# A change to a kernel

A Trainium2 kernel in raw Bass. Each change is traced through the code before it is run; then its result is given, and at the end why.

## The inputs

From the reference program:

~~~python
kernel_name = 'mk_decoder_postln_d2_seqx_r8_3a3897'
~~~

The reference program's inputs, by name, type and shape:

~~~text
x: float32 [32, 128, 128]
ctx_1024: float32 [32, 77, 128]
mask_Bx1x1xS2_if1: int32 [32, 1, 1, 77]
L0_attn_w_q: float32 [16, 64, 128]
L0_attn_w_k: float32 [16, 64, 128]
L0_attn_w_v: float32 [16, 64, 128]
L0_attn_w_o: float32 [128, 1024]
L0_xattn_Wq: float32 [128, 128]
L0_xattn_bq: float32 [128]
L0_xattn_Wk: float32 [128, 128]
L0_xattn_bk: float32 [128]
L0_xattn_Wv: float32 [128, 128]
L0_xattn_bv: float32 [128]
L0_xattn_Wo: float32 [128, 128]
L0_xattn_bo: float32 [128]
L0_xattn_w1: float32 [64, 3]
L0_xattn_b1: float32 [64]
L0_xattn_w2: float32 [64, 64]
L0_xattn_b2: float32 [64]
L0_xattn_w3: float32 [1, 64]
L0_xattn_b3: float32 [1]
L0_ffn_router_w: float32 [8, 128]
L0_ffn_expert_weights: float32 [8, 128, 128]
L1_attn_in_proj_w: float32 [512, 128]
L1_attn_conv_w: float32 [256, 1, 4]
L1_attn_conv_b: float32 [256]
L1_attn_x_proj_w: float32 [96, 256]
L1_attn_dt_proj_w: float32 [256, 64]
L1_attn_dt_proj_b: float32 [256]
L1_attn_A_log: float32 [256, 16]
L1_attn_D: float32 [256]
L1_attn_out_proj_w: float32 [128, 256]
L1_xattn_Wv: float32 [8, 8]
L1_xattn_Wk: float32 [8, 8]
L1_xattn_Wq: float32 [8, 8]
L1_xattn_Wo: float32 [128, 128]
L1_xattn_bo: float32 [128]
L1_ffn_gate_w: float32 [8, 128]
L1_ffn_w1: float32 [8, 128, 128]
L1_ffn_b1: float32 [8, 128]
L1_ffn_w2: float32 [8, 128, 128]
L1_ffn_b2: float32 [8, 128]
L1_ffn_w3: float32 [8, 128, 128]
L1_ffn_b3: float32 [8, 128]
L1_ffn_sw1: float32 [256, 128]
L1_ffn_sw2: float32 [256, 128]
L1_ffn_sw3: float32 [128, 256]
~~~

## The kernel

This version passes the check below. Parts that the changes do not touch are left out, as marked.

~~~python
from contextlib import ExitStack
import concourse.bass as bass
from concourse import mybir
F32 = mybir.dt.float32
BF16 = mybir.dt.bfloat16
I32 = mybir.dt.int32
ALU = mybir.AluOpType
ACT = mybir.ActivationFunctionType
X = mybir.AxisListType.X
P = 128
B = 32
G = 4
NG = B // G
W = G * P
SC = 77
# ... lines 16 to 18 left out
E = 8
DI, NS, DR, KC = 256, 16, 64, 4
# ... lines 21 to 28 left out
def tail_dve_variance(c, dve, n):
    dve.wait_ge(c.xs_loaded, (n + 1) * 16)
    dve.tensor_tensor(c.resid[:, :, :], c.y_bank[:, :].rearrange("p (j d) -> p j d", j=G), c.xs[:, :, :],
                      ALU.add).then_inc(c.resid_done, 1)
# ... lines 33 to 39 left out
    dve.tensor_scalar(c.var_eps[:, :], c.meanvar[:, :, 1], EPS, None, ALU.add).then_inc(c.var_done, 1)
def tail_dve_norm(c, dve, n):
# ... lines 42 to 45 left out
    for j in range(G):
        last = dve.tensor_scalar(c.ys[:, j, :], c.resid[:, j, :], c.meanvar[:, j, 0:1], c.rstd[:, j:j + 1],
                                 ALU.subtract, ALU.mult)
# ... lines 49 to 60 left out
        last = pe.transpose(bank[:, j * P:(j + 1) * P], c.ys[:, j, :], c.w["ident"][:, :])
    last.then_inc(c.y_transposed, 1)
def tail_act(c, act, n, bank):
# ... lines 64 to 67 left out
    act.activation(c.yTs[:, :], bank[:, :], ACT.Copy).then_inc(c.yT_copied, 1)
# ... lines 69 to 76 left out
def store_x(c, sp, n, g, target, target_T):
    sp.wait_ge(c.y_normed, n + 1)
    sp.dma_start(target[:, bass.ds(g * G, G), :], c.ys[:, :, :]).then_inc(c.y_stored, 16)
    if target_T is not None:
# ... lines 81 to 115 left out
def causal_attention(c, nc, stage):
# ... lines 117 to 141 left out
    with nc.Block() as block:
# ... lines 143 to 151 left out
        def _(pe):
# ... lines 153 to 205 left out
            def project_out(g, half):
                j = half // 2
                pe.wait_ge(outT_copied, g * (G * 2) + (half + 3))
                if half == 0:
                    pe.wait_ge(c.resid_done, g + n0 + 1)
                for m in range(4):
                    hp = 4 * (half % 2) + m
                    last = pe.matmul(c.y_bank[:, j * P:(j + 1) * P], heads_outT[:, half % 2, m, :],
                                     c.w["a_wo"][:, hp, :], start=(hp == 0), stop=(hp == 7))
                last.then_inc(outT_used, 1)
            with pe.Fori(0, NG) as g:
                project(g, 0, range(CH))
                for s in range(G * NQ + 5):
# ... lines 219 to 226 left out
                    if s >= 6 and s % 2 == 0:
                        project_out(g, (s - 6) // 2)
                tail_pe(c, pe, g + n0, outT_bank[0])
        @block.scalar
        def _(act):
            def copy_projection(g, j, chunks):
                for ch in chunks:
# ... lines 234 to 240 left out
                    src = proj_bank[ch % 2]
                    if ch < 4:
                        dst = (qT, kT)[ch // 2][:, r, 4 * (ch % 2):4 * (ch % 2) + 4, :]
                        act.activation(dst, src[:, :].rearrange("p (m t) -> p m t", m=4), ACT.Copy)\
                            .then_inc(proj_copied, 1)
                    else:
                        dst = v[:, r, 8 * (ch - 4):8 * (ch - 3), :]
                        act.activation(dst, src[:, :].rearrange("p (h d) -> p h d", h=8), ACT.Copy)\
                            .then_inc(proj_copied, 1)
            def exp(g, q):
                act.wait_ge(scores_shifted, g * (G * NQ) + (q + 1 + 2))
                act.activation(probs[:, q % 4, :, :], probs[:, q % 4, :, :], ACT.Exp, scale=float(AD) ** -0.5)\
                    .then_inc(probs_done, 1)
            def copy_probsT(g, q):
                act.wait_ge(transposed, g * (G * NQ) + (q + 1 + 4))
                act.wait_ge(pv_done, g * (G * NQ) + (q - 1 + 8))
                act.activation(probsT[:, q % 2, :, :], probsT_bank[:, :].rearrange("p (m t) -> p m t", m=4),
                               ACT.Copy).then_inc(probsT_copied, 1)
            def copy_outT(g, half):
                act.wait_ge(pv_done, g * (G * NQ) + (2 * half + 2 + 8))
                act.wait_ge(outT_used, g * (G * 2) + (half + 1))
                act.activation(heads_outT[:, half % 2, :, :], outT_bank[half % 2][:, :].rearrange("p (m t) -> p m t", m=4),
                               ACT.Copy).then_inc(outT_copied, 1)
# ... lines 264 to 277 left out
        def _(dve):
            def shift(g, q):
# ... lines 280 to 282 left out
                src = score_bank[q % 2][:, :].rearrange("p (m t) -> p m t", m=4)
                dve.tensor_reduce(row_max[:, q % 2, :], src, X, ALU.max)
                dve.drain()
                dve.tensor_tensor(probs[:, q % 4, :, :], src,
                                  row_max[:, q % 2, :].unsqueeze(2).broadcast_to([P, 4, P]),
                                  ALU.subtract).then_inc(scores_shifted, 1)
            def normalise(g, q):
                dve.wait_ge(probs_done, g * (G * NQ) + (q + 1))
                dve.tensor_reduce(row_sum[:, q % 2, :], probs[:, q % 4, :, :], X, ALU.add)
# ... lines 292 to 294 left out
                dve.tensor_tensor(probs[:, q % 4, :, :], probs[:, q % 4, :, :],
                                  row_inv[:, q % 2, :].unsqueeze(2).broadcast_to([P, 4, P]),
                                  ALU.mult).then_inc(normed, 1)
# ... lines 298 to 307 left out
def cross_attention(c, nc, stage):
# ... lines 309 to 311 left out
    NC = 4
    HC = XH // NC
# ... lines 314 to 338 left out
    ring_done, ring_free = sem(pre + "ring_done"), sem(pre + "ring_free")
# ... lines 340 to 345 left out
    if tempered:
        SCALE = XD ** -0.5
# ... lines 348 to 361 left out
    else:
        SCALE = float(P) ** -0.5
# ... lines 364 to 389 left out
    with nc.Block() as block:
# ... lines 391 to 396 left out
        def _(pool):
            def spread_keys(g, j):
                if j == 0:
                    pool.wait_ge(ring_free, k_free[0])
                pool.wait_ge(scores_done, g * G + (j + 1))
                pool.tensor_tensor(keys[:, j, :, :], k_sb[:, j, :].unsqueeze(1).broadcast_to([P, HC, SC]),
                                   own_head, ALU.mult).then_inc(keys_done, 1)
            def spread_values(g, j):
                block = v_spread[0:SC, j, :, :]
                own = bass.AP(block.tensor, block.offset, [block.ap[0], [HC * QF, NC], [QF + XD, HC], [1, XD]])
                src = v_sb[0:SC, j * P:(j + 1) * P].rearrange("p (q m d) -> p q m d", q=NC, m=HC)
                pool.wait_ge(pv_done, (g * G + (j + 1)) * NC)
                pool.tensor_tensor(own, src, v_bias[0:SC, :].rearrange("p (q m d) -> p q m d", q=NC, m=HC),
                                   ALU.add).then_inc(v_spread_done, 1)
            def scale(b, j):
# ... lines 412 to 414 left out
                pool.tensor_tensor(probs[:, j, :, :], raw[:, j, :, :],
                                   inv_t[:, j, :].unsqueeze(2).broadcast_to([P, XH, SC]),
                                   ALU.mult).then_inc(scaled, 1)
            def normalise(b, j):
                pool.wait_ge(sum_inverted, b * G + (j + 1))
                inverse = row_inv[:, j, :].unsqueeze(2).broadcast_to([P, XH, SC])
                pool.tensor_tensor(probs[:, j, :, :], probs[:, j, :, :], inverse, ALU.mult).then_inc(normed, 1)
            k_free = [None]
            def ahead(g, b, tail, base):
                if g is not None:
# ... lines 425 to 427 left out
                if tail is not None:
                    tail_pool(c, pool, tail + n0)
                if b is not None:
                    if tempered:
                        scale(b, 0)
                        scale(b, 1)
                    normalise(b, 0)
            def middle(g, b, base):
                if b is not None:
                    for j in range(1, G):
                        if tempered and j + 1 < G:
                            scale(b, j + 1)
                        normalise(b, j)
                if g is not None:
                    pool.wait_ge(ring_free, base + 2)
# ... lines 443 to 453 left out
        def _(pe):
            def entry(number):
                pe.wait_ge(ring_free, number + 1)
            def scores(g, j, base_q):
                if j == 0:
                    if tempered:
                        pe.wait_ge(ring_free, base_q + 3)
# ... lines 461 to 464 left out
                for q in range(NC):
                    out = score_banks[:, q, :, :]
                    if not tempered:
                        bias = key_bias[:, bass.ds(g * G + j, 1), :].broadcast_to([P, HC, SC])
                        pe.matmul(out, c.ident16[:, :], bias, start=True, stop=False)
# ... lines 470 to 492 left out
            def ahead(g, b, tail, base):
                if g is not None:
                    project(g, base)
                    scores(g, 0, base)
                if tail is not None:
                    tail_pe(c, pe, tail + n0, c.y_bank)
            def temperature_layer(g, k, base, order):
# ... lines 500 to 506 left out
                else:
                    pe.wait_ge(ring_free, base + order.index(f"mlp{k - 1}") + 3)
                    rows, weight, source = ((64, w["w1"], feats), (P, w["w2"], hidden1), (P, w["w3"], hidden2))[k - 1]
                    last = pe.matmul(out[0:rows, 0:G * XH], weight[:, :], source[:, :], start=True, stop=True)
# ... lines 511 to 521 left out
            def times_v(b, u, base, order):
# ... lines 523 to 526 left out
                pe.wait_ge(ring_free, base + (order.index(f"chunk{u}") + 3))
# ... lines 528 to 531 left out
            def project_out(b, j):
                pe.wait_ge(outT_copied, b * G + (j + 2))
                if j == 0:
                    pe.wait_ge(c.resid_done, b + n0 + 1)
                    if not c.last:
                        pe.wait_ge(c.yT_copied, b + n0 + 1)
                y = c.y_bank[:, j * P:(j + 1) * P]
                pe.matmul(y, heads_outT[:, j % 2, :], w["wo"][:, :], start=True, stop=False)
                pe.matmul(y, c.w["ones_row"][:, :], w["bo"][:, :], start=False, stop=True).then_inc(out_done, 1)
            def middle(g, b, base):
                order = middle_entries(g is not None, b is not None)
                for t in range(T + 3):
                    if g is not None and t in SCORES_AT:
# ... lines 545 to 547 left out
                    if b is not None:
# ... lines 549 to 552 left out
                        if t >= 6 and (t - 6) % NC == 0:
                            project_out(b, (t - 6) // NC)
# ... lines 555 to 561 left out
        def _(act):
            def first_exp(g, j):
                act.wait_ge(shift_done, g * G + (j + 2))
                act.wait_ge(sums_done, g * G + (j + 1))
                for power in (1, 2):
                    act.activation(exp1[:, j % 2, power - 1, :, :], raw[:, j, :, :], ACT.Exp,
                                   scale=power * SCALE).then_inc(exp1_done, 1)
            def exp(b, j):
                if tempered:
                    act.wait_ge(scaled, b * G + (j + 5))
                    act.activation(probs[:, j, :, :], probs[:, j, :, :], ACT.Exp, scale=0.5).then_inc(probs_done, 1)
                else:
                    act.wait_ge(shift_done, b * G + (j + 2))
                    act.wait_ge(pv_done, (b * G + (j + 1)) * NC)
                    act.activation(probs[:, j, :, :], raw[:, j, :, :], ACT.Exp, scale=SCALE).then_inc(probs_done, 1)
            def copy_queries(g, source, base):
                act.wait_ge(scores_done, g * G + 4)
                bias = w["bq"] if tempered else None
                for q in range(NC):
                    rows = slice(q * QF, (q + 1) * QF)
                    last = act.activation(q_quad[rows, q, :], source[rows, :], ACT.Identity,
                                          bias=bias[rows, 0:1] if tempered else 0.0)
                return last
            def ahead(g, b, tail, base):
                if g is not None:
# ... lines 587 to 589 left out
                    for i, name in enumerate(A_ENTRIES):
                        src = ring_bank[i % 2]
                        act.wait_ge(ring_done, base + (i + 1))
                        if name == "q":
                            act.activation(qT[:, :], src[:, :], ACT.Identity, bias=w["bq"][:, 0:1])
                            last = copy_queries(g, src, base)
                        elif name == "v":
                            act.wait_ge(v_spread_done, g * G + 1)
                            last = act.activation(v_sb[0:SC, :], src[0:SC, :], ACT.Copy)
                        else:
# ... lines 600 to 602 left out
                            last = act.activation(
                                k_sb[:, part:part + js, :], src[:, 0:js * SC].rearrange("p (j t) -> p j t", j=js),
                                ACT.Identity, bias=w["bk"][:, 0:1] if tempered else 0.0)
                        last.then_inc(ring_free, 1)
                if b is not None:
                    exp(b, 0)
                    exp(b, 1)
                if g is not None and tempered:
                    first_exp(g, 0)
                if tail is not None:
                    tail_act(c, act, tail + n0, c.y_bank)
            def temperature_layer(g, k, base, order):
                number = order.index(f"mlp{k}")
                src = ring_bank[number % 2]
                act.wait_ge(ring_done, base + (number + 1))
                out, rows, func, bias = ((feats, 3, ACT.Identity, w["feat_bias"]), (hidden1, 64, ACT.Gelu, w["b1"]),
                                         (hidden2, 64, ACT.Gelu, w["b2"]), (log_t, P, ACT.Identity, w["b3"]))[k]
                act.activation(out[:, :], src[0:rows, 0:G * XH], func, bias=bias[:, 0:1]).then_inc(ring_free, 1)
                if k == 3:
                    act.wait_ge(clipped, g + 1)
                    act.wait_ge(scaled, g * G + 4)
                    act.activation(inv_t[:, :, :].rearrange("p j h -> p (j h)"), clip_t[:, :], ACT.Exp, scale=-1.0)\
                        .then_inc(inv_t_ready, 1)
            def copy_chunk(b, u, base, order):
# ... lines 627 to 629 left out
                act.activation(probsT[0:SC, u % 2, :, :],
                               ring_bank[number % 2][0:SC, :].rearrange("p (m t) -> p m t", m=HC), ACT.Copy)\
                    .then_inc(ring_free, 1)
            def copy_outT(b, j):
                act.wait_ge(pv_done, (b * G + j) * NC + (NC + T))
                act.wait_ge(out_done, b * G + (j + 1))
                act.activation(heads_outT[:, j % 2, :], pv_bank[:, 0:P], ACT.Copy).then_inc(outT_copied, 1)
            def middle(g, b, base):
                order = middle_entries(g is not None, b is not None)
                for t in range(T + 3):
                    if f"mlp{t - MLP_AT}" in order:
                        temperature_layer(g, t - MLP_AT, base, order)
                    if b is not None:
# ... lines 643 to 648 left out
                    if g is not None and tempered and t - 2 in SCORES_AT:
                        first_exp(g, SCORES_AT.index(t - 2))
            ones_credit(act, [(ring_free, 2), (outT_copied, 1), (probs_done, 4)])
            act.wait_ge(zeros_set, 1)
            if not tempered:
                act.wait_ge(w_qk_done, 1)
                act.activation(w_qk[:, :], pv_bank[:, 0:P], ACT.Copy).then_inc(w_qk_copied, 1)
            run(act.Fori, ahead, middle)
        @block.vector
        def _(dve):
# ... lines 659 to 666 left out
            def sums(g, j):
                dve.wait_ge(exp1_done, (g * G + j) * 2 + 2)
                dve.tensor_reduce(sum1[:, j, :], exp1[:, j % 2, 0, :, :], X, ALU.add)
                dve.tensor_reduce(sum2[:, j, :], exp1[:, j % 2, 1, :, :], X, ALU.add).then_inc(sums_done, 1)
            def statistics(g):
                dve.tensor_reduce(qsum[:, :], qT[:, :].rearrange("p (j t) -> p j t", j=G), X, ALU.add)
                dve.tensor_reduce(ksum[:, :], k_sb[:, :, :], X, ALU.add)
                dve.drain()
                dve.reciprocal(inv1[:, :, :], sum1[:, :, :])
                dve.tensor_tensor(qk_sum[:, :], ksum[:, :], qsum[:, :], ALU.mult)
                dve.drain()
                dve.tensor_tensor(sum2[:, :, :], sum2[:, :, :], inv1[:, :, :], ALU.mult)
                dve.tensor_tensor(qk_heads[:, :, :], qk_sum[:, :].unsqueeze(2).broadcast_to([P, G, XH]),
                                  c.w["head_of"][:, :].unsqueeze(1).broadcast_to([P, G, XH]), ALU.mult)
                dve.drain()
                dve.tensor_tensor(sum2[:, :, :], sum2[:, :, :], inv1[:, :, :], ALU.mult).then_inc(feats_ready, 1)
            def clip(g, log_t_free):
                dve.wait_ge(ring_free, log_t_free)
                dve.tensor_scalar(clip_t[:, :], log_t[:, :], LOG_T_MIN, LOG_T_MAX, ALU.max, ALU.min)\
                    .then_inc(clipped, 1)
            def invert_sum(b, j):
                dve.wait_ge(probs_done, b * G + (j + 5))
                dve.tensor_reduce(row_sum[:, j, :], probs[:, j, :, :], X, ALU.add)
                dve.drain()
                dve.reciprocal(row_inv[:, j, :], row_sum[:, j, :]).then_inc(sum_inverted, 1)
            def ahead(g, b, tail, base):
                if tail is not None:
                    dve.wait_ge(out_done, tail * G + (G + 2))
                    tail_dve_variance(c, dve, tail + n0)
                if g is not None:
                    shift(g, 0)
                if tail is not None:
                    tail_dve_norm(c, dve, tail + n0)
                if b is not None:
                    invert_sum(b, 0)
                    invert_sum(b, 1)
            def middle(g, b, base):
                order = middle_entries(g is not None, b is not None)
                for j in range(G):
                    if g is not None and j + 1 < G:
                        shift(g, j + 1)
                    if b is not None and j + 2 < G:
                        invert_sum(b, j + 2)
                    if g is not None and tempered:
                        sums(g, j)
                if g is not None and tempered:
# ... lines 713 to 717 left out
            else:
                dve.wait_ge(mask_loaded, 16)
                dve.tensor_scalar(key_bias[:, :, :].rearrange("p b t -> p (b t)"), mask_int[:, :], 0, -1e20,
                                  ALU.is_equal, ALU.mult).then_inc(mask_ready, 1)
            run(dve.Fori, ahead, middle)
    memory.close()
class Router:
    def __init__(self, c, sb, sem, pre, weight):
        self.c, self.weight = c, weight
# ... lines 727 to 733 left out
    def pe(self, pe, g, bank):
        for j in range(G):
            last = pe.matmul(bank[:, j * E:(j + 1) * E], self.c.xTs[:, j * P:(j + 1) * P], self.weight[:, :],
# ... lines 737 to 741 left out
    def dve(self, dve, g, bank):
# ... lines 743 to 750 left out
        dve.tensor_reduce(self.total[:, :], self.probs[:, :, :], X, ALU.add)
# ... lines 752 to 754 left out
        dve.tensor_tensor(self.probs[:, :, :], self.probs[:, :, :],
                          self.inverse[:, :].unsqueeze(2).broadcast_to(wide), ALU.mult)
# ... lines 757 to 762 left out
        dve.tensor_tensor(self.equal[:, :, :, :], self.equal[:, :, :, :],
                          self.c.w["earlier"][:, :, :].unsqueeze(1).broadcast_to([P, G, E, E]), ALU.mult)
        dve.drain()
        dve.tensor_tensor(self.above[:, :, :, :], self.above[:, :, :, :], self.equal[:, :, :, :], ALU.add)
        dve.drain()
        dve.tensor_reduce(self.rank[:, :, :], self.above[:, :, :, :], X, ALU.add)
# ... lines 769 to 773 left out
        last = pe.matmul(out[:, j * P:(j + 1) * P], router.w[:, j, e:e + 1].broadcast_to([P, P]),
                         c.w["ident"][:, :], start=True, stop=True)
    return last
def linear_experts(c, nc, stage):
# ... lines 778 to 785 left out
    probs_w, bias = sb("e_probs_w", [P, G, E]), sb("e_bias", [P, G])
    w_done, scaled_done, used = sem("e_w_done"), sem("e_scaled_done"), sem("e_used")
    w_bank = [bank(1), bank(2)]
    with nc.Block() as block:
# ... lines 790 to 825 left out
        def _(dve):
            ones_credit(dve, [(scaled_done, 2), (used, R)])
            with dve.Fori(0, NG) as g:
                wide = [P, G, E]
                router.dve(dve, g, bank(0))
                dve.tensor_tensor(router.w[:, :, :], router.probs[:, :, :], router.chosen[:, :, :], ALU.mult)
                dve.drain()
                dve.tensor_reduce(top_sum[:, :], router.w[:, :, :], X, ALU.add)
                dve.drain()
                dve.tensor_scalar(top_sum[:, :], top_sum[:, :], 1e-6, None, ALU.add)
# ... lines 836 to 838 left out
                dve.tensor_tensor(router.w[:, :, :], router.w[:, :, :],
                                  router.inverse[:, :].unsqueeze(2).broadcast_to(wide), ALU.mult)\
                    .then_inc(router.routed, 1)
                dve.drain()
                dve.tensor_tensor(probs_w[:, :, :], router.probs[:, :, :], router.w[:, :, :], ALU.mult)
                for e in range(E):
# ... lines 845 to 848 left out
                    dve.tensor_tensor(scaled[:, e % R, :], w_bank[e % 2][:, :], c.xTs[:, :], ALU.mult)\
                        .then_inc(scaled_done, 1)
                dve.tensor_reduce(bias[:, :], probs_w[:, :, :], X, ALU.add)
                dve.drain()
                dve.wait_ge(c.xs_loaded, (g + n0 + 1) * 16)
                for j in range(G):
                    dve.tensor_scalar(c.xs[:, j, :], c.xs[:, j, :], bias[:, j:j + 1], None, ALU.add)
# ... lines 856 to 859 left out
def gated_experts(c, nc, stage):
# ... lines 861 to 864 left out
    NSH = 2
# ... lines 866 to 877 left out
    with nc.Block() as block:
# ... lines 879 to 886 left out
        def _(pe):
            def weight(g, s):
# ... lines 889 to 924 left out
            with pe.Fori(0, NG) as g:
# ... lines 926 to 928 left out
                for s in range(NI + 2):
# ... lines 930 to 933 left out
                    if NSH <= s + 1 < NI:
                        weight(g, s + 1)
# ... lines 936 to 942 left out
        def _(act):
            ones_credit(act, [(hidden_done, 2)])
            with act.Fori(0, NG) as g:
                router.act(act, g)
                for s in range(NI):
# ... lines 948 to 950 left out
                    bias = c.w["f_b1"][:, s - NSH:s - NSH + 1] if s >= NSH else 0.0
                    act.activation(hidden[:, s % 2, :], h_bank[s % 2][:, :], ACT.Silu, bias=bias)\
                        .then_inc(hidden_done, 1)
                    if s >= NSH:
                        act.wait_ge(gate_done, n + 3)
                        act.activation(gate[:, s % 2, :], gate_bank[s % 2][:, :], ACT.Identity,
                                       bias=c.w["f_b3"][:, s - NSH:s - NSH + 1]).then_inc(gate_copied, 1)
                tail_act(c, act, g + n0, out_bank)
        @block.vector
        def _(dve):
            def scale(g, s):
# ... lines 962 to 964 left out
                dve.scalar_tensor_tensor(scaled[:, e % 2, :], w_bank[e % 2][:, :], 0.0, c.xTs[:, :],
                                         ALU.max, ALU.mult).then_inc(scaled_done, 1)
            def mask(g, s):
                e = s - NSH
                dve.wait_ge(gate_copied, g * E + (e + 1))
                dve.scalar_tensor_tensor(gate[:, s % 2, :], w_bank[e % 2][:, :], 0.0, gate[:, s % 2, :],
                                         ALU.is_ge, ALU.mult).then_inc(masked, 1)
            def multiply(g, s):
                n = g * NI + s
                if s < NSH:
# ... lines 975 to 977 left out
                    dve.tensor_tensor(product[:, s % 2, :], gate_bank[s % 2][:, :], hidden[:, s % 2, :],
                                      ALU.mult).then_inc(product_done, 1)
# ... lines 980 to 984 left out
                dve.scalar_tensor_tensor(product[:, s % 2, :], out_bank[:, :], c.w["f_b2"][:, e:e + 1],
                                         gate[:, s % 2, :], ALU.add, ALU.mult).then_inc(product_done, 1)
            ones_credit(dve, [(gate_done, 2), (masked, 2), (product_done, 2), (summed, 2)])
            with dve.Fori(0, NG) as g:
                router.dve(dve, g, router_bank)
                dve.tensor_tensor(router.w[:, :, :], router.probs[:, :, :], router.chosen[:, :, :], ALU.mult)
                dve.drain()
                dve.scalar_tensor_tensor(router.w[:, :, :], router.chosen[:, :, :], -1.0, router.w[:, :, :],
                                         ALU.add, ALU.add).then_inc(router.routed, 1)
                for s in range(NI + 1):
                    if s > NSH:
                        mask(g, s - 1)
                    if NSH <= s + 1 < NI:
                        scale(g, s + 1)
# ... lines 999 to 1003 left out
def mamba(c, nc, stage):
# ... lines 1005 to 1008 left out
    TD = DI // P
    U = NS * TD
    R, RD, RC = 4, 8, 4
    L = P + 1
    BC = 2 * NS
# ... lines 1014 to 1016 left out
    padded = sb("m_padded", [P, TD, G, P + KC - 1])
    conv, u = sb("m_conv", [P, TD, W]), sb("m_u", [P, TD, W])
# ... lines 1019 to 1026 left out
    minus_a, diagonal = sb("m_minus_a", [P, TD, NS]), sb("m_diagonal", [P, TD, P])
# ... lines 1028 to 1033 left out
    ring_done, ring_free = sem("m_ring_done"), sem("m_ring_free")
# ... lines 1035 to 1047 left out
    def by_sequence(columns):
        return columns.rearrange("p (j t) -> p j t", j=G)
    def number(h, name):
        return h * NE + ENTRIES.index(name)
    def run(fori, front, group, tail):
# ... lines 1053 to 1057 left out
        tail(NG - 1)
    with nc.Block() as block:
        @block.sync
        def _(sp):
            sp_stage_ahead(c, sp, with_ctx=False)
        @block.gpsimd
        def _(pool):
            def add_linear(h):
                pool.wait_ge(lost_done, h + 1)
                pool.tensor_tensor(positive[:, :, :], positive[:, :, :], lost[:, :, :], ALU.subtract)\
                    .then_inc(linear_done, 1)
            def group(g, h, tail):
                for m in range(U):
                    n = m // TD
                    pool.wait_ge(scanned, g * U + (m + 1 + RD))
                    pool.wait_ge(c_copied, g * NS + (n + 2))
                    pool.wait_ge(summed, g * U + (m + 1))
                    pool.tensor_tensor(by_sequence(read[:, m % R, :]), unit(state, m % R),
                                       by_sequence(c_wide[:, n % RC, :]), ALU.mult).then_inc(read_done, 1)
                    if m == 5 and tail is not None:
                        tail_pool(c, pool, tail + n0)
                    if m == 28 and h is not None:
                        add_linear(h)
            for buffer in (padded, decay, drive, dt_in, parts):
                last = pool.memset(buffer[:], 0.0)
            last.then_inc(zeros_set, 1)
            run(pool.Fori, add_linear, group, lambda g: tail_pool(c, pool, g + n0))
        @block.tensor
        def _(pe):
            def entry(h, name, products):
                pe.wait_ge(ring_free, number(h, name) + 1)
                out = ring_bank[ENTRIES.index(name) % 2]
                for i, (rows, weights, operand) in enumerate(products):
                    last = pe.matmul(out[0:rows, :], weights, operand, start=(i == 0), stop=(i == len(products) - 1))
                    if name == "dt" and i == 0:
                        last.then_inc(c.xTs_used, 1)
                last.then_inc(ring_done, 1)
            def front_step(h, n):
                if n == 0:
                    pe.wait_ge(c.xTs_loaded, (h + n0 + 1) * 16)
                    for t in range(TD):
                        entry(h, f"in{t}", [(P, c.w["m_in"][:, t * P:(t + 1) * P], c.xTs[:, :])])
                for t in range(TD):
                    if n == 4 + t:
                        entry(h, f"z{t}", [(P, c.w["m_in"][:, (TD + t) * P:(TD + t + 1) * P], c.xTs[:, :])])
                if n == 7:
                    pe.wait_ge(u_done, h * TD + TD)
                    entry(h, "dt", [(DR, c.w["m_x_proj"][:, t, 0:DR], u[:, t, :]) for t in range(TD)])
                if n == 8:
                    entry(h, "bc", [(3 * BC, c.w["m_x_proj"][:, t, DR:DR + 3 * BC], u[:, t, :]) for t in range(TD)])
                if n == 9:
                    pe.wait_ge(ring_free, number(h, "dt") + 3)
                for t in range(TD):
                    if n == 9 + t:
                        entry(h, f"delta{t}", [(P, c.w["m_dt"][:, t * P:(t + 1) * P], dt_in[:, :])])
            def broadcast_b(g, n):
                pe.wait_ge(drive_done, (g * NS + n + 1) * 2)
                pe.matmul(b_bank[n % 2][:, :], part_rows[:, n:n + 1].broadcast_to([P, P]), parts[:, :],
                          start=True, stop=True).then_inc(b_done, 1)
            def broadcast_c(g, n):
                pe.wait_ge(c_copied, g * NS + (n + 1))
                pe.matmul(c_bank[:, :], part_rows[:, NS + n:NS + n + 1].broadcast_to([P, P]), parts[:, :],
                          start=True, stop=True).then_inc(c_done, 1)
            def project_out(g):
                pe.wait_ge(y_ready, g * TD + 4)
                pe.wait_ge(c.resid_done, g + n0 + 1)
                if not c.last:
                    pe.wait_ge(c.yT_copied, g + n0 + 1)
                for j in range(G):
                    for t in range(TD):
                        last = pe.matmul(c.y_bank[:, j * P:(j + 1) * P], y[:, t, j * P:(j + 1) * P],
                                         c.w["m_out"][:, t, :], start=(t == 0), stop=(t == TD - 1))
                last.then_inc(out_done, 1)
            def front(h):
                for n in range(NS):
                    front_step(h, n)
            def group(g, h, tail):
                pe.wait_ge(parts_ready, g + 1)
# ... lines 1136 to 1151 stand in the diff
                        pe.matmul(sum_bank[t][:, :], c.w["ident"][:, :], read[:, m % R, :],
# ... lines 1153 to 1159 stand in the diff
                tail_pe(c, pe, g + n0, c.y_bank)
            pe.wait_ge(zeros_set, 1)
            pe.wait_ge(setup_done, 1)
            run(pe.Fori, front, group, tail)
        @block.scalar
        def _(act):
            def taken(h, name):
                act.wait_ge(ring_done, number(h, name) + 1)
                return ring_bank[ENTRIES.index(name) % 2]
# ... lines 1169 to 1176 stand in the diff
                        act.activation(u[:, t, :], conv[:, t, :], ACT.Silu).then_inc(u_done, 1)
                    act.preload_act_table_set(LOG_EXP)
                    for t in range(TD):
                        act.wait_ge(gate_done, h + 1)
                        act.activation(z[:, t, :], taken(h, f"z{t}")[:, :], ACT.Copy).then_inc(ring_free, 1)
                if n == 10:
                    act.activation(dt_in[0:DR, :], taken(h, "dt")[0:DR, :], ACT.Copy).then_inc(ring_free, 1)
                    src = taken(h, "bc")
                    act.activation(high[:, :], src[0:3 * BC, :], ACT.Copy)
                    act.activation(bc[:, :], src[0:3 * BC, :], ACT.Copy).then_inc(ring_free, 1)
                if n == 13:
                    for t in range(TD):
                        src = taken(h, f"delta{t}")
                        bias = c.w["m_dt_bias"][:, t:t + 1]
                        act.activation(exp_v[:, t, :], src[:, :], ACT.Abs, bias=bias).then_inc(abs_done, 1)
                        act.activation(positive[:, t, :], src[:, :], ACT.Relu, bias=bias).then_inc(ring_free, 1)
                    act.wait_ge(abs_done, h * TD + TD)
                    act.activation(exp_v[:, :, :], exp_v[:, :, :], ACT.Exp, scale=-1.0).then_inc(exp_v_done, 1)
                if n == 13:
                    act.wait_ge(rest_done, h + 1)
                    act.activation(mid[:, :], rest[:, :], ACT.Copy).then_inc(mid_done, 1)
                if n == 15:
                    act.wait_ge(one_plus_done, h + 1)
                    act.activation(log_part[:, :, :], one_plus[:, :, :], ACT.Ln).then_inc(log_done, 1)
                if n == 15:
                    act.wait_ge(rest2_done, h + 1)
                    act.wait_ge(c_done, h * NS + 1)
                    for rows, part in ((slice(0, BC), high), (slice(BC, 2 * BC), mid), (slice(2 * BC, 3 * BC), rest2)):
                        last = act.activation(parts[rows, :], part[rows, :], ACT.Copy)
                    last.then_inc(parts_ready, 1)
            def front(h):
                for n in range(NS):
                    front_step(h, n)
            def copy_c(g, n):
                act.wait_ge(c_done, g * NS + (n + 2))
                act.wait_ge(read_done, (g * NS + n) * TD + 2)
                act.activation(c_wide[:, n % RC, :], c_bank[:, :], ACT.Copy).then_inc(c_copied, 1)
            def group(g, h, tail):
                act.wait_ge(delta_done, g + 1)
                for n in range(NS):
                    for t in range(TD):
                        m = n * TD + t
                        act.wait_ge(scanned, g * U + (m + 1))
                        act.activation(unit(decay, m % RD), by_sequence(delta[:, t, :]), ACT.Exp,
# ... lines 1221 to 1227 stand in the diff
                        act.wait_ge(y_ready, g * TD + 2)
                        act.activation(gate[:, :, :], z[:, :, :], ACT.Silu).then_inc(gate_done, 1)
                        if h is None:
                            act.preload_act_table_set(LOG_EXP)
                    if h is not None:
                        front_step(h, n)
                copy_c(g, NS - 1)
            act.preload_act_table_set(LOG_EXP)
            act.activation(minus_a[:, :, :], c.w["m_a_log"][:, :, :], ACT.Exp).then_inc(a_exp, 1)
            act.wait_ge(zeros_set, 1)
            act.wait_ge(setup_done, 1)
            ones_credit(act, [(ring_free, 2), (c_copied, 1), (gate_done, 1)])
            run(act.Fori, front, group, lambda g: tail_act(c, act, g + n0, c.y_bank))
# ... lines 1241 to 1260 stand in the diff
                if m == 20:
                    dve.wait_ge(ring_free, number(h, "bc") + 3)
                    dve.tensor_tensor(rest[:, :], bc[:, :], high[:, :], ALU.subtract).then_inc(rest_done, 1)
                if m == 25:
                    dve.wait_ge(exp_v_done, h + 1)
                    dve.tensor_scalar(one_plus[:, :, :], exp_v[:, :, :], 1.0, None, ALU.add).then_inc(one_plus_done, 1)
                if m == 26:
                    dve.wait_ge(mid_done, h + 1)
                    dve.tensor_tensor(rest2[:, :], rest[:, :], mid[:, :], ALU.subtract).then_inc(rest2_done, 1)
                if m == 27:
                    dve.wait_ge(one_plus_done, h + 1)
                    dve.scalar_tensor_tensor(lost[:, :, :], one_plus[:, :, :], -1.0, exp_v[:, :, :],
                                             ALU.add, ALU.subtract).then_inc(lost_done, 1)
            def make_delta(h):
                dve.wait_ge(linear_done, h + 1)
                dve.wait_ge(log_done, h + 1)
                dve.wait_ge(decay_done, h * U + 1)
                dve.tensor_tensor(delta[:, :, :], positive[:, :, :], log_part[:, :, :], ALU.add).then_inc(delta_done, 1)
            def make_du(h):
                dve.wait_ge(delta_done, h + 1)
                dve.tensor_tensor(du[:, :, :], delta[:, :, :], u[:, :, :], ALU.mult)
                dve.drain()
            def drive_unit(g, m):
                n, t = m // TD, m % TD
                dve.wait_ge(b_done, g * NS + (n + 1))
                dve.wait_ge(scanned, g * U + (m + 1 + RD - R))
                dve.tensor_tensor(unit(drive, m % R), by_sequence(b_bank[n % 2][:, :]), by_sequence(du[:, t, :]),
                                  ALU.mult).then_inc(drive_done, 1)
            def scan_unit(g, m):
                dve.wait_ge(decay_done, g * U + (m + 2))
                dve.wait_ge(drive_done, g * U + (m + 5))
                dve.wait_ge(read_done, g * U + (m + 1 + R))
                dve.tensor_tensor_scan(state[:, m % R, :], decay[:, m % RD, :], drive[:, m % R, :], 0.0,
                                       ALU.mult, ALU.add).then_inc(scanned, 1)
            def gated_output(g):
                for t in range(TD):
                    dve.wait_ge(summed, g * U + (U - TD + t + 5))
                    if t == 0:
                        dve.wait_ge(gate_done, g + 2)
# ... lines 1300 to 1306 stand in the diff
                    tail_dve_variance(c, dve, g + n0)
                if m == 9:
                    tail_dve_norm(c, dve, g + n0)
            def front(h):
                for m in range(U):
                    front_step(h, m)
                make_delta(h)
                make_du(h)
            def group(g, h, tail):
                drive_unit(g, 0)
                for m in range(U):
                    if m + 1 < U:
                        drive_unit(g, m + 1)
                    if m == U - 1 and h is not None:
                        make_delta(h)
                    scan_unit(g, m)
                    if h is not None:
                        front_step(h, m)
                    if tail is not None:
                        tail_step(tail, m)
                if h is not None:
                    make_du(h)
            def tail(g):
                for m in range(U):
                    tail_step(g, m)
            dve.wait_ge(a_exp, 1)
            dve.tensor_scalar(minus_a[:, :, :], minus_a[:, :, :], -1.0, None, ALU.mult)
            for t in range(TD):
                dve.tensor_scalar(diagonal[:, t, :], c.w["ident"][:, :], c.w["m_d"][:, t:t + 1], None, ALU.mult)
            dve.tensor_copy(part_rows[:, :], c.w["m_part_rows"][:, :]).then_inc(setup_done, 1)
            dve.wait_ge(zeros_set, 1)
            ones_credit(dve, [(drive_done, 4), (scanned, RD), (read_done, 2 * R), (summed, 4), (y_ready, 2), (out_done, 1),
                              (decay_done, 1), (c_done, 1)])
            run(dve.Fori, front, group, tail)
    memory.close()
KEPT = ["ident", "minus_half"]
EARLY = ["causal", "a_wq", "a_wk", "a_wv", "a_wo"]
WEIGHTS = {
    "ident": ([P, P], F32), "causal": ([P, P], F32), "minus_half": ([P, G], F32),
    "a_wq": ([P, AH * AD], F32), "a_wk": ([P, AH * AD], F32), "a_wv": ([P, AH * AD], F32),
    "a_wo": ([P, 8, P], F32),
    "earlier": ([P, E, E], F32), "e_router": ([P, E], F32), "e_experts": ([P, E, P], F32),
    "m_in": ([P, 2 * DI], F32), "m_conv": ([P, 2, KC], F32), "m_conv_bias": ([P, 2], F32),
    "m_x_proj": ([P, 2, DR + 6 * NS], F32), "m_part_rows": ([P, 2 * NS], F32), "m_dt": ([P, DI], F32), "m_dt_bias": ([P, 2], F32),
    "m_a_log": ([P, 2, NS], F32), "m_d": ([P, 2], F32), "m_out": ([P, 2, P], F32),
    "f_router": ([P, E], F32), "f_w1": ([P, E, P], F32), "f_w2": ([P, E, P], F32), "f_w3": ([P, E, P], F32),
    "f_b1": ([P, E], F32), "f_b2": ([P, E], F32), "f_b3": ([P, E], F32),
    "f_sw1": ([P, 2, P], F32), "f_sw2": ([P, 2, P], F32), "f_sw3": ([P, 2, P], F32),
    "ones_row": ([1, P], F32), "head_of": ([P, XH], F32),
    "own_head": ([P, 4], F32),
    "x0_wq": ([P, P], F32), "x0_wk": ([P, P], F32), "x0_wv": ([P, P], F32), "x0_wo": ([P, P], F32),
    "x0_bq": ([P, 1], F32), "x0_bk": ([P, 1], F32), "x0_bv": ([SC, P], F32), "x0_bo": ([1, P], F32),
    "x0_select": ([P, 3, 3], F32), "x0_feat_bias": ([3, 1], F32),
    "x0_w1": ([3, 64], F32), "x0_b1": ([64, 1], F32), "x0_w2": ([64, P], F32), "x0_b2": ([64, 1], F32),
    "x0_w3": ([64, P], F32), "x0_b3": ([P, 1], F32),
    "x1_wq": ([P, P], F32), "x1_wk": ([P, P], F32), "x1_wv": ([P, P], F32), "x1_wo": ([P, P], F32),
    "x1_bo": ([1, P], F32),
}
def decoder(nc, dram, out, stages=(0, 1, 2, 3, 4, 5)):
    c = Core()
    c.x_dram = dram["x"].rearrange("b p d -> p b d")
    c.xT_dram = dram["xT"]
    c.dram = dram
    c.out_dram = out.rearrange("b p d -> p b d")
    c.sem = nc.alloc_semaphore
    c.sb = lambda name, shape, dtype=F32: nc.alloc_sbuf_tensor(name, shape, dtype)
    psum = nc.alloc_psum_tensor("psum", [P, 8, 512], F32)
    c.psum = psum
    c.bank = lambda i: psum[:, i, :]
    c.y_bank = c.bank(7)
    early_memory = ExitStack()
    late = [name for name in WEIGHTS if name not in EARLY + KEPT]
    c.w = {name: c.sb("w_" + name, *WEIGHTS[name]) for name in KEPT + late}
    c.ident16, c.zeros16, c.causal16 = (c.sb(name, [P, n], BF16) for name, n in
# ... lines 1381 to 1424 left out
        c.last = stage == stages[-1]
# ... lines 1426 to 1434 left out
def block_diagonal(weight):
    import numpy as np
    out = np.zeros((P, P), weight.dtype)
    for h in range(XH):
        out[h * XD:(h + 1) * XD, h * XD:(h + 1) * XD] = weight
# ... lines 1440 to 1447 left out
def layouts(a):
# ... lines 1449 to 1451 left out
    d = {
# ... lines 1453 to 1463 left out
        "m_in": a["L1_attn_in_proj_w"].T, "m_conv": by_block(a["L1_attn_conv_w"][:, 0, :]),
        "m_conv_bias": by_block(a["L1_attn_conv_b"]),
        "m_x_proj": by_block(np.concatenate([a["L1_attn_x_proj_w"].T] + [a["L1_attn_x_proj_w"][DR:].T] * 2, 1)),
        "m_part_rows": ((token[:, None] % (2 * NS) == np.arange(2 * NS)[None, :]) & (token[:, None] < 6 * NS)).astype(f32),
# ... lines 1468 to 1507 left out
~~~

## The check

Each version is built for the chip and then run in the instruction-level simulator with its race detector on. The run must end, and the outputs must be finite and agree with the reference within bounds. A version can fail by a data race, a semaphore race, a deadlock, NaN or inf, wrong values, a read of memory that it has not written, or a refusal by the build. The simulator fills memory that was never written with NaN and refuses most reads of bytes that still belong to an earlier tile. The race detector takes semaphore waits and drains, with what follows from them, as order. Queue order serves between TensorE's matmuls and transposes, except in the row-tile case below; on another engine it does not order a compute instruction's write after an earlier compute instruction's read, whatever the distance. It also counts as data races, when nothing orders them, two engines on one PSUM bank and 32-partition quadrant, reads included; two matmuls from different row tiles of one tiling mode into one bank and quadrant; and two Pool instructions in which different Q7 cores both read or both write the same 16 partitions, the cores being counted from each operand's start partition. A wait on an engine's compute instruction covers its earlier compute instructions. Most reads of SBUF or PSUM bytes last written under another tensor's name are refused, padding included.

## Change 1, to the kernel above

~~~diff
--- before.py
+++ after.py
@@ -1136,16 +1136,17 @@
                 broadcast_b(g, 0)
                 broadcast_c(g, 0)
                 broadcast_b(g, 1)
-                if tail is not None:
-                    project_out(tail)
+                if h is not None:
+                    front_step(h, 0)
+                broadcast_c(g, 1)
                 pe.wait_ge(y_ready, g * TD + 2)
                 for t in range(TD):
                     pe.matmul(sum_bank[t][:, :], diagonal[:, t, :], u[:, t, :], start=True, stop=False)
                 for n in range(NS):
                     if n + 2 < NS:
                         broadcast_b(g, n + 2)
-                    if n + 1 < NS:
-                        broadcast_c(g, n + 1)
+                    if n + 2 < NS:
+                        broadcast_c(g, n + 2)
                     for t in range(TD):
                         m = n * TD + t
                         pe.wait_ge(read_done, g * U + (m + 1 + 2 * R))
@@ -1153,7 +1154,9 @@
                                   start=False, stop=(n == NS - 1)).then_inc(summed, 1)
                     if n == 5 and tail is not None:
                         tail_pe(c, pe, tail + n0, c.y_bank)
-                    if h is not None:
+                    if n == 0 and tail is not None:
+                        project_out(tail)
+                    if n > 0 and h is not None:
                         front_step(h, n)
             def tail(g):
                 project_out(g)
@@ -1169,8 +1172,10 @@
             def front_step(h, n):
                 if n == 3:
                     for t in range(TD):
-                        act.activation(padded[:, t, :, KC - 1:], by_sequence(taken(h, f"in{t}")[:, :]), ACT.Copy)\
-                            .then_inc(ring_free, 1)
+                        src = taken(h, f"in{t}")
+                        act.activation(conv[:, t, :], src[:, :], ACT.Identity, scale=c.w["m_conv"][:, t, KC - 1:KC],
+                                       bias=c.w["m_conv_bias"][:, t:t + 1])
+                        act.activation(padded[:, t, :, KC - 1:], by_sequence(src[:, :]), ACT.Copy).then_inc(ring_free, 1)
                 if n == 8:
                     for t in range(TD):
                         act.wait_ge(conv_done, h * TD + (t + 1))
@@ -1221,7 +1226,7 @@
                                        scale=minus_a[:, t, n:n + 1]).then_inc(decay_done, 1)
                     if n >= 1:
                         copy_c(g, n - 1)
-                    if n == 6 and tail is not None:
+                    if n == 9 and tail is not None:
                         tail_act(c, act, tail + n0, c.y_bank)
                     if n == 8:
                         act.wait_ge(summed, g * U + 5)
@@ -1241,20 +1246,17 @@
         @block.vector
         def _(dve):
             def tap(h, k, t):
-                if k == 0:
+                if k == 1:
                     dve.wait_ge(ring_free, number(h, f"in{t}") + 3)
                 first = KC - 1 - k
                 src = padded[:, t, :, first:first + P]
                 out = by_sequence(conv[:, t, :])
                 weight = c.w["m_conv"][:, t, first:first + 1]
-                if k == 0:
-                    last = dve.tensor_scalar(out, src, weight, c.w["m_conv_bias"][:, t:t + 1], ALU.mult, ALU.add)
-                else:
-                    last = dve.scalar_tensor_tensor(out, src, weight, out, ALU.mult, ALU.add)
+                last = dve.scalar_tensor_tensor(out, src, weight, out, ALU.mult, ALU.add)
                 if k == KC - 1:
                     last.then_inc(conv_done, 1)
             def front_step(h, m):
-                if 4 <= m < 4 + KC * TD:
+                if 6 <= m < 4 + KC * TD:
                     tap(h, (m - 4) // TD, m % TD)
                     if m % TD == TD - 1:
                         dve.drain()
@@ -1300,7 +1302,7 @@
                         dve.wait_ge(out_done, g + 1)
                     dve.tensor_tensor(y[:, t, :], sum_bank[t][:, :], gate[:, t, :], ALU.mult).then_inc(y_ready, 1)
             def tail_step(g, m):
-                if m == 1:
+                if m == 0:
                     gated_output(g)
                 if m == 5:
                     dve.wait_ge(out_done, g + 2)
~~~

### Trace

1. The diff, hunk by hunk.
 - PE `group`, preamble: `project_out(tail)` leaves. `front_step(h, 0)` (ring banks, `xTs_loaded`, `ring_free`, `ring_done`) and `broadcast_c(g, 1)` (`c_bank`, `c_copied`, `c_done`) enter.
 - PE loop: `broadcast_c` runs two ahead. `project_out(tail)` sits at the end of n=0 (`y_bank`, `out_done`). `front_step(h, n)` runs only for n>0.
 - ACT n==3: a new Identity from the ring bank writes `conv[:, t, :]`, with `m_conv` as scale and `m_conv_bias` as bias.
 - ACT: `tail_act` moves from n=6 to n=9.
 - DVE: tap k=0 is removed, and its `ring_free` wait moves to k=1 (m=6,7).
 - DVE: `gated_output` moves from m=1 to m=0.

2. Conv values. Old k=0 had first=3, so it read `padded[..., 3:3+P]`, the current token, times `m_conv[:, t, 3:4]` plus bias. The Identity computes scale*in+bias from the same source and the same weight column. `src[:, :]` is 512 columns and W = 4*128 = 512. Scale and bias are [P,1] SBUF operands, PSUM is a legal ScalarE input, and SBUF is a legal output. Identity is in ScalarE use already, and the Trainium skill's ScalarE page lists identity as filler in every table set. The values match.

3. Does DVE read `conv` before ACT wrote it? Tap k=1 waits `ring_free >= number+3`. With 2 credits, that is entry number+1 real increments. The increment sits on the `padded` copy, which follows the Identity on ACT, and a wait covers earlier instructions of that engine. For t=1 at m=7 the wait is on in1. Later taps k=2 (m=8,9) and k=3 (m=10,11) follow a drain at each odd m. Closed.

4. Does ACT overwrite `conv` while something still reads it? Old readers are the DVE taps and the ACT Silu, both at front h-1. ACT waited `conv_done` before each Silu, so the DVE is covered. The Silu read is on ACT itself, where queue order does not serve. The write waits `ring_done` of in{t} of h; PE issued that matmul after `pe.wait_ge(u_done, (h-1)*TD + TD)` at its step 7, and `u_done` is incremented by those Silus. Ordered. For h=0 there is no earlier reader.

5. Ring bank release. PE entry k waits `ring_free >= k+1`, real k-1, so entry k-2 is released. The only increment is after both ACT reads. The bank is safe.

6. `c_bank` with the new lead. `broadcast_c(g, n)` still waits `c_copied >= g*NS+n+1`; less 1 credit, copy n-1 is complete. `c_wide` slots: `copy_c(n)` waits real reads 2(gNS+n-3), which ends with unit pair n-4. Slots are not overrun. Calls: c0 and c1 in the preamble, c2 at n=0, c15 at n=13, each once.

7. Can the preamble stall? c1 needs copy c0, on ACT at n=1 after decays 2 and 3: `scanned >= gU+4`, less 4 credits, is the previous group only. The in0 and in1 entries need deltas of the previous front freed (ACT step 13). `xTs_loaded` was formerly needed before DVE m=4, ahead of residual m=5 and norm m=9, so it does not need this tail's norm. The SP lines are left out. The `y_ready >= 2g+2` wait needs `gated_output(tail)`, now at DVE m=0 after scan 0, which needs drives 0 and 1 (b0) and decay 0. All are available.

8. Can the loop stall? At iteration n, c(n+2) needs `copy_c(n+1)` at ACT iteration n+2, hence decays up to 2n+5, scans 0..2n+1, ACT front steps up to n+1 and DVE steps up to 2n, while PE has done front steps up to n-1 and 2n sums.
 - n=0: scans 0 and 1 need b0 and b1; both are issued.
 - Reads: scan 2n+1 needs 2n-2 reads; the last of them needs fewer sums than 2n. Fine.
 - n=3: DVE m=6 needs in0 from ACT step 3, PE step 0. Fine.
 - n=7: ACT step 8 needs z1, PE step 5. Fine.
 - n=9: ACT step 10 needs `bc` from PE step 8, the last one already issued. This is tight and it holds.
 - n=12: ACT step 13 needs delta1, PE step 10. Fine.
 - n=13: DVE m=25 and m=26 need ACT step 13. Fine.
 - PE step 7 waits `u_done` from ACT step 8, which c9 already required; step 9 waits dt freed at ACT step 10, likewise.

9. Is `parts` rewritten under a PE read? ACT at n=15 waits `c_done >= h*NS+1`, real h*NS, that is c15 of g. At n=13 `broadcast_b(15)` is issued before `broadcast_c(15)`, so both readers are covered.

10. `project_out(tail)` at n=0. It waits `y_ready >= tail*TD+4`, real 2*tail+2, so both y halves are written. It writes `y_bank` after `resid_done` and `yT_copied` of the previous tail, which belong to group g-1 even with `tail_act` at n=9. DVE m=5 waits `out_done >= tail+2`. PE reaches it without DVE m=5, since c2 needs only scans 0 and 1. The sum accumulation stays open in other banks, and clearing bits touches only bank 7.

11. `gated_output` at m=0: `summed` and `gate_done` of tail come from the previous group; `out_done >= tail+1` protects `y`. PE's start matmuls into the sum banks wait `y_ready`, after the DVE reads. In the final `tail`, `tail_step(g, 0)` still calls it.

12. `tail_act` at n=9. Its opening lines are left out. Were rstd made there, DVE m=9 would wait on ACT n=9, whose decays need scans up to 15. The printed text has `tail_pool` placed at unit 5 and a [P,G] `minus_half` weight, which point to Pool making rstd; the visible ACT work is the `yTs` copy. PE transposes at n=5, DVE norm at m=9, and neither needs the copy. Between n=6 and n=9 the gate Silu at n=8 waits only one real sum and the old `y_ready`. No cycle is shown.

13. `u` overwritten at ACT step 8: the gate wait `summed >= gU+5` comes first and covers the diagonal matmuls that read `u`. Closed.

14. Weighing. No fault is found. The riskiest access is ACT's new write of `conv`, closed by PE's `u_done` wait and DVE's moved `ring_free` wait. The tightest dependence is `bc` at PE iteration 9. Residual doubt lies in the unprinted tail and SP lines. The forecast is a pass.

Verdict before the run: it passes the check (chance of passing: 88 in 100).

### Result

The version passed the check.

## Why change 1 passed

A near version deadlocked:

~~~text
DeadlockException: Deadlock detected!
simulate(): machine quiescent with 7 timeline(s) still parked — deadlock:
  Core 0: ACT waits for PE, PE waits for ACT.
  The program has branches, so an instruction said to be still to come may never run.
  Core 0: ACT is stuck at I-9059 (FusedRegOps, just before kernel.py:68): y_transposed (Sem106) is 25 and must be >= 26. PE I-4590 (Matmult, kernel.py:61) would add 1, but comes 8 instructions after I-4577, where PE is stuck; 5 more instructions would add to it.
[cut]
~~~

From that version to this one:

~~~diff
--- before.py
+++ after.py
@@ -1227,5 +1227,5 @@
                     if n >= 1:
                         copy_c(g, n - 1)
-                    if n == 6 and tail is not None:
+                    if n == 9 and tail is not None:
                         tail_act(c, act, tail + n0, c.y_bank)
                     if n == 8:
~~~

The easiest place to break was the pairing of PE's longer lead with ACT's tail. PE now runs `broadcast_c(g, n + 2)` before `if n == 5 and tail is not None:` reaches `tail_pe`. At n=5 that is `broadcast_c(g, 7)`, which waits `c_copied` for g*NS+8. Less the one credit, copies 0 to 6 must be complete. ACT makes copy 6 at its n=7.

In the near version `tail_act` stood at ACT's n=6, ahead of that copy. ACT waited there for the transposes, and PE waited for copy 6 before issuing them. The message names ACT's side: `y_transposed` is 25 and must be 26, and the PE transpose that would add 1 lies behind the place where PE is stuck. PE's wait is not printed in what remains of the message; `c_copied` is likely, by this count.

`if n == 9 and tail is not None:` places copies 0 to 8 before `tail_act`, so PE can pass its n=5. The old lead needed only copy 5 at PE's n=5, and ACT makes it at n=6 just before `tail_act`; that is why n=6 worked before. The rule comes from the code: a wait must not stand ahead, on its own queue, of the increment that its producer needs.

On a chip. No chip run of this version is shown, and a pass in the simulator leaves that open.

The trace in hindsight. The forecast was right, but the trace did not see why `tail_act` had to move. Step 12 tested n=9 for new cycles and not the copy 6 that PE's n=5 needs.

False, with `scanned` credited by RD=8:
- Step 7: "less 4 credits"; it is 8, so the wait is g*U-4 real scans.
- Step 8: "scans 0..2n+1"; decay 2n+5 needs scans only up to 2n-3.
- Step 10: "c2 needs only scans 0 and 1"; c2 needs none of this group. The sums at n=0 need scans 0 and 1.
- Step 12: "need scans up to 15"; decay 19 needs scans up to 11.

No conclusion changes. Steps 7 and 12 rested on left-out SP and tail lines; the pass settles that doubt for the simulator.

To carry over. When a producer loop on one engine is made to run one step further ahead, recount which consumer step each of its waits now needs, and check that no other wait on the consumer's queue, such as a tail that needs a later instruction of the producer, stands before that step.
